# A change to a kernel

A Trainium2 kernel in Tile for eight cores. Each change is traced through the code before it is run; then its result is given, and at the end why.

## The inputs

From the reference program:

~~~python
kernel_name = 'mk_hybrid_d1_jaxref_r8_ef69be'
~~~

The reference program's inputs, by name, type and shape, before any split over the cores:

~~~text
L0_attn_a_hidden_states: bfloat16 [2, 1024, 256]
L0_attn_a_Wq: bfloat16 [256, 256]
L0_attn_a_bq: bfloat16 [256]
L0_attn_a_Wk: bfloat16 [256, 256]
L0_attn_a_bk: bfloat16 [256]
L0_attn_a_Wv: bfloat16 [256, 256]
L0_attn_a_bv: bfloat16 [256]
L0_attn_a_Wo: bfloat16 [256, 256]
L0_attn_a_bo: bfloat16 [256]
L0_attn_b_wq: bfloat16 [256, 256]
L0_attn_b_wk: bfloat16 [256, 64]
L0_attn_b_wv: bfloat16 [256, 64]
L0_attn_b_wo: bfloat16 [256, 256]
L0_ffn_w_gate: bfloat16 [256, 1024]
L0_ffn_w_up: bfloat16 [256, 1024]
L0_ffn_w_down: bfloat16 [1024, 256]
~~~

## The kernel

This version passes the check below.

~~~python
from contextlib import ExitStack, nullcontext
import ml_dtypes
import numpy as np
from concourse import bass, mybir
from concourse.libnrt import (
    PhysicalAddress,
    get_dma_mask_from_physical,
    logical_to_physical_core_id,
)
F32 = mybir.dt.float32
BF16 = mybir.dt.bfloat16
F16 = mybir.dt.float16
I32 = mybir.dt.int32
AF = mybir.ActivationFunctionType
OP = mybir.AluOpType
ENG = mybir.EngineType
P = 128
D = 256
H = 32
HD = 8
EPS = 1e-5
SCALE = 1.0 / float(np.sqrt(8.0))
GROUPS = [list(range(8))]
KVW = 208
def input_shard_spec():
    return {"L0_attn_a_hidden_states": ("core_a", None, None)}
def _peer(arm, rank):
    base = arm.logical - arm.logical % 8
    me = int(arm) % 128
    ph = logical_to_physical_core_id(base + rank, arm.node_id_4, trn_type="TRN2") % 128
    return PhysicalAddress.from_phys(ph), get_dma_mask_from_physical(me, ph)
def _split_engines(masks):
    n = 16 // len(masks)
    taken, out = 0, []
    for m in masks:
        free = [e for e in range(16) if (m & ~taken) >> e & 1][:n]
        assert len(free) == n
        s = sum(1 << e for e in free)
        taken |= s
        out.append(s)
    return out, n
def kernel(tc, ins, outs):
    nc = tc.nc
    V, A, G, T, S = nc.vector, nc.scalar, nc.gpsimd, nc.tensor, nc.sync
    x_in = ins["L0_attn_a_hidden_states"]
    out = outs[0]
    bf = ml_dtypes.bfloat16
    j = np.arange(P)[:, None]
    i = np.arange(P)[None, :]
    eye = np.eye(P, dtype=np.float32)
    negd0 = np.where(j < i, -1e10, 0.0).astype(np.float32)
    keep0 = (j >= i).astype(np.float32)
    keep1 = (j < i).astype(np.float32)
    c_tab = nc.inline_tensor(np.concatenate([eye, negd0, keep0, keep1], axis=1).astype(bf), name="ctab")
    c_eyeh = nc.inline_tensor(eye.astype(np.float16), name="eyeh")
    keepw = np.stack([keep1 if (k % 4) > 0 else np.ones_like(keep1) for k in range(8)]).astype(bf)
    c_keepw = nc.inline_tensor(keepw, name="keepw")
    blk = (np.arange(P)[:, None] // HD == np.arange(16)[None, :]).astype(bf)
    c_blk = nc.inline_tensor(blk, name="blk")
    jrow = np.tile(np.repeat(3 - np.arange(4), 64), 2).reshape(1, 512)
    c_j = nc.inline_tensor(np.ascontiguousarray(np.broadcast_to(jrow, (P, 512)).astype(np.int32)), name="jtab")
    with ExitStack() as es:
        cp = es.enter_context(tc.sbuf_pool(name="const", bufs=1))
        wp = es.enter_context(tc.sbuf_pool(name="work", bufs=2))
        pp = es.enter_context(tc.sbuf_pool(name="probs", bufs=4))
        ps_s = es.enter_context(tc.psum_pool(name="ps_s", bufs=2))
        ps_m = es.enter_context(tc.psum_pool(name="ps_m", bufs=2))
        ps_pv = es.enter_context(tc.psum_pool(name="ps_pv", bufs=2))
        pid = S.partition_id()
        xt = cp.tile([P, 8, D], BF16, name="xt")
        xrows = x_in[0]
        def load_x(s):
            base = ((pid + s) % 4) * 256
            S.dma_start(
                out=xt[:, 2 * s : 2 * s + 2, :],
                in_=xrows[bass.ds(base, 256), :].rearrange("(t p) f -> p t f", p=P),
            )
        def load_w(eng, name, cols):
            t = cp.tile([P, 2, cols], BF16, name="w_" + name)
            eng.dma_start(out=t[:], in_=ins[name].rearrange("(k p) c -> p k c", p=P))
            return t
        def load_col(eng, name):
            t = cp.tile([P, 2], BF16, name="c_" + name)
            with nc.allow_non_contiguous_dma(reason="bias columns"):
                eng.dma_start(out=t[:], in_=ins[name].rearrange("(k p) -> p k", p=P))
            return t
        def load_row(eng, name):
            t = cp.tile([P, D], BF16, name="r_" + name)
            eng.dma_start(out=t[:], in_=ins[name][:].partition_broadcast(P))
            return t
        blkm = cp.tile([P, 16], BF16, name="blkm")
        A.dma_start(out=blkm[:], in_=c_blk[:, :])
        wq = load_w(A, "L0_attn_a_Wq", D)
        load_x(0)
        identh_t = cp.tile([P, P], F16, name="identh")
        S.dma_start(out=identh_t[:], in_=c_eyeh[:, :])
        identh = identh_t[:]
        wk = load_w(S, "L0_attn_a_Wk", D)
        bqc = load_col(S, "L0_attn_a_bq")
        bkc = load_col(S, "L0_attn_a_bk")
        wv = load_w(S, "L0_attn_a_Wv", D)
        bvb = load_row(S, "L0_attn_a_bv")
        load_x(1)
        load_x(2)
        load_x(3)
        xh = cp.tile([64, 4, D], BF16, name="xh")
        S.dma_start(out=xh[:], in_=xrows[bass.ds((pid % 4) * 256, 256), :].rearrange("(a p) f -> p a f", p=64))
        bob = load_row(S, "L0_attn_a_bo")
        wg = load_w(S, "L0_ffn_w_gate", 1024)
        wu = load_w(S, "L0_ffn_w_up", 1024)
        wd = cp.tile([P, 2, 4, D], BF16, name="wd")
        S.dma_start(out=wd[:], in_=ins["L0_ffn_w_down"].rearrange("(g p j) c -> p g j c", g=2, p=P))
        jt = cp.tile([P, 512], I32, name="jt")
        S.dma_start(out=jt[:], in_=c_j[:, :])
        wqb0 = load_w(S, "L0_attn_b_wq", D)
        wkb0 = load_w(S, "L0_attn_b_wk", 64)
        wvb = load_w(S, "L0_attn_b_wv", 64)
        ct = cp.tile([P, 4, P], BF16, name="ct")
        S.dma_start(out=ct[:], in_=c_tab[:, :].rearrange("p (a f) -> p a f", a=4))
        ident, nd0, kp0, kp1 = (ct[:, a, :] for a in range(4))
        kpw_t = cp.tile([P, P], BF16, name="kpw_t")
        S.dma_start(out=kpw_t[:], in_=c_keepw[bass.ds(pid, 1), :, :].rearrange("o p f -> (o p) f"))
        woh = cp.tile([P, 2, D], BF16, name="woh")
        wobh = cp.tile([P, 2, D], BF16, name="wobh")
        woa_v = ins["L0_attn_a_Wo"].rearrange("(k i d) n -> i k d n", i=2, d=8)
        wob_v = ins["L0_attn_b_wo"].rearrange("(v c i d) n -> c i v d n", v=8, c=2, i=2)
        for i2 in range(2):
            for c2 in range(2):
                S.dma_start(out=woh[c2 * 64 : c2 * 64 + 64, i2, :], in_=woa_v[i2, c2 * 8 : c2 * 8 + 8])
                S.dma_start(out=wobh[c2 * 64 : c2 * 64 + 64, i2, :], in_=wob_v[c2, i2])
        mhalf = cp.tile([P, 1], F32, name="mhalf")
        G.memset(mhalf[:], -0.5)
        epst = cp.tile([P, 1], F32, name="epst")
        V.memset(epst[:], EPS)
        warm = cp.tile([P, 1], F32, name="warm")
        A.activation(warm[:], epst[:], AF.Sqrt)
        msk = cp.tile([P, 16, 64], BF16, name="msk")
        V.tensor_copy(msk[:], blkm[:].unsqueeze(2).to_broadcast([P, 16, 64]))
        def evac_T(src, n, dst=None, tag="xnT"):
            pst = ps_m.tile([P, 2, n], F16, name="ps_t", tag="m")
            for c in range(2):
                T.transpose(pst[:, c, :], src[:, c * P : (c + 1) * P], identh[0:n, 0:n])
            if dst is None:
                dst = wp.tile([P, 2, n], F16, name="xT", tag=tag + str(n))[:]
            V.tensor_copy(dst, pst[:])
            return dst
        def stats(xa, n):
            st = wp.tile([n, 6], F32, name="st", tag="st")
            V.bn_stats(st[:], xa)
            mv = wp.tile([n, 2], F32, name="mv", tag="mv")
            V.bn_aggr(mv[:], st[:])
            return mv
        def rstd_pool(mv, n):
            ve = wp.tile([n, 1], F32, name="ve", tag="ve")
            V.tensor_scalar(ve[:], mv[:, 1:2], EPS, None, OP.add)
            r = wp.tile([n, 1], F32, name="r", tag="r")
            G.tensor_tensor(r[:], ve[:], mhalf[0:n, :], OP.pow)
            return r
        def rstd_act(mv, n):
            sd = wp.tile([n, 1], F32, name="sd", tag="sd")
            A.activation(sd[:], mv[:, 1:2], AF.Sqrt, bias=epst[:])
            r = wp.tile([n, 1], F32, name="ra", tag="ra")
            V.reciprocal(r[:], sd[:])
            return r
        def normed(xa, mv, r, n):
            xn = wp.tile([n, D], F16, name="xn", tag="xn")
            V.tensor_scalar(xn[:], xa, mv[:, 0:1], r[:], OP.subtract, OP.mult)
            return xn[:]
        KT = [cp.tile([P, 8, P], BF16, name="KT%d" % c) for c in range(2)]
        VA = cp.tile([P, 8, H, 9], BF16, name="VA")
        QB = [[cp.tile([P, 16, P], BF16, name="QB%d%d" % (h, c)) for c in range(2)] for h in range(2)]
        xbo = cp.tile([64, 4, D], F32, name="xbo")
        def expand_q(dst, q, tok):
            V.tensor_tensor(dst[:, :, tok], q[:, tok].unsqueeze(1).to_broadcast([P, 16, 64]), msk[:], OP.mult)
        HALF = (slice(0, 64), slice(64, P))
        def proj_q(t, xnT, c, eng):
            psq = ps_m.tile([P, P], F32, name="psq", tag="m")
            for kt in range(2):
                T.matmul(psq[:], wq[:, kt, c * P : (c + 1) * P], xnT[:, kt, :], start=kt == 0, stop=kt == 1)
            qs = wp.tile([P, P], BF16, name="qs", tag="qs")
            if eng is A:
                A.activation(qs[:], psq[:], AF.Identity, bias=bqf[:, c : c + 1])
            else:
                V.tensor_scalar(qs[:], psq[:], bqf[:, c : c + 1], None, OP.add)
            return qs
        def proj_k(t, xnT, cs):
            psk = ps_m.tile([P, 2, P], F32, name="psk", tag="m")
            for c in cs:
                for kt in range(2):
                    T.matmul(psk[:, c, :], wk[:, kt, c * P : (c + 1) * P], xnT[:, kt, :],
                             start=kt == 0, stop=kt == 1)
                V.tensor_scalar(KT[c][:, t, :], psk[:, c, :], bkf[:, c : c + 1], None, OP.add)
        def proj_v(t, xnT):
            psv = ps_m.tile([P, D], F32, name="psv", tag="m")
            for kt in range(2):
                T.matmul(psv[:], xnT[:, kt, :], wv[:, kt, :], start=kt == 0, stop=kt == 1)
            V.tensor_tensor(VA[:, t, :, 0:8], psv[:].rearrange("p (h d) -> p h d", d=8),
                            bvb[:].rearrange("p (h d) -> p h d", d=8), OP.add)
        bqf = cp.tile([P, 2], F32, name="bqf")
        bkf = cp.tile([P, 2], F32, name="bkf")
        def scores(u):
            sp = ps_s.tile([P, 1024], F32, name="sp", tag="s")
            neg = u["neg"]
            for b in range(2):
                q = u["q"](b)
                dst = sp[:, b * 512 : b * 512 + 512]
                if len(q.shape) == 3:
                    qdst = dst.rearrange("p (h t) -> p h t", h=q.shape[1])
                else:
                    qdst = dst.rearrange("p (v h t) -> p v h t", v=q.shape[1], h=q.shape[2])
                T.matmul(qdst, u["kt"], q, start=True, stop=neg is None)
                if neg is not None:
                    T.matmul(dst.rearrange("p (h t) -> p h t", t=64), ident,
                             neg.unsqueeze(1).to_broadcast([P, 8, 64]), start=False, stop=True)
            u["pr"] = pp.tile([P, 1024], BF16, name="pr", tag="p")
            A.activation(u["pr"][:], sp[:], AF.Exp, scale=SCALE)
            if u["keep"] is not None:
                pr3 = u["pr"][:].rearrange("p (h t) -> p h t", t=64)
                V.tensor_tensor(pr3, pr3, u["keep"].unsqueeze(1).to_broadcast([P, 16, 64]), OP.mult)
        def weigh(u):
            for k in range(8):
                T.matmul(u["out"](k), u["pr"][:, k * P : (k + 1) * P], u["v"](k),
                         start=u["first"] and k == 0, stop=u["last"], skip_group_check=True)
        pending = []
        chains = []
        def advance(done=False):
            for ch in list(chains):
                for _ in ch:
                    if not done:
                        break
                else:
                    chains.remove(ch)
        def push(u, lag=2):
            if u is not None:
                scores(u)
                pending.append(u)
            while len(pending) > (lag if u is not None else 0):
                w = pending.pop(0)
                weigh(w)
                if w["after"] is not None:
                    chains.append(w["after"]())
            advance(done=u is None)
        def attn_out(parts, w, xres):
            rl = wp.tile([P, 16], F32, name="rlh", tag="rlh")
            cx = wp.tile([P, 16, 8], F16, name="cxh", tag="cxh")
            for sl, pv in parts:
                V.reciprocal(rl[sl, :], pv[:, :, 8])
            for sl, pv in parts:
                V.tensor_tensor(cx[sl], pv[:, :, 0:8], rl[sl, :].unsqueeze(2).to_broadcast([pv.shape[0], 16, 8]), OP.mult)
            yield
            pst = ps_m.tile([P, P], F16, name="ps_c", tag="m")
            T.transpose(pst[:], cx[:].rearrange("p h d -> p (h d)"), identh)
            cT = wp.tile([P, P], F16, name="cTh", tag="cTh")
            V.tensor_copy(cT[:], pst[:])
            yield
            pso = ps_m.tile([64, D], F32, name="pso", tag="m")
            for i2 in range(2):
                T.matmul(pso[:], cT[:, i2 * 64 : i2 * 64 + 64], w[:, i2, :], start=i2 == 0, stop=i2 == 1)
            x1 = wp.tile([64, D], F32, name="x1", tag="x1", bufs=4)
            V.tensor_tensor(x1[:], pso[:], xres, OP.add)
            return x1
        def ln_T(x1, dst=None):
            mv = stats(x1, 64)
            r = rstd_pool(mv, 64)
            xn = normed(x1, mv, r, 64)
            yield
            yield
            return evac_T(xn, 64, dst)
        wg4 = wg[:].rearrange("p k (g q j) -> p k g j q", g=2, j=4)
        wu4 = wu[:].rearrange("p k (g q j) -> p k g j q", g=2, j=4)
        def ffn(x1, dst, silu=False):
            hT = yield from ln_T(x1)
            pg = ps_m.tile([P, 2, 4, 64], F32, name="pg", tag="m")
            pu = ps_m.tile([P, 2, 4, 64], F32, name="pu", tag="m")
            fl = lambda t: t[:].rearrange("p g j q -> p (g j q)")
            new = lambda name, dt=F32: wp.tile([P, 2, 4, 64], dt, name=name, tag=name)
            ga = new("ga")
            for dst_ps, w4 in ((pg, wg4), (pu, wu4)):
                for g in range(2):
                    yield
                    for jj in range(4):
                        for kt in range(2):
                            T.matmul(dst_ps[:, g, jj, :], w4[:, kt, g, jj, :], hT[:, kt, :],
                                     start=kt == 0, stop=kt == 1)
                if dst_ps is pg:
                    if silu:
                        A.activation(fl(ga), fl(pg), AF.Silu)
                    else:
                        th = new("th")
                        A.activation(fl(th), fl(pg), AF.Tanh, scale=0.5)
                        V.scalar_tensor_tensor(fl(ga), fl(th), 1.0, fl(pg), OP.add, OP.mult)
            hh = new("hh")
            V.tensor_tensor(fl(hh), fl(ga), fl(pu), OP.mult)
            ke = new("ke", I32)
            V.scalar_tensor_tensor(fl(ke), fl(hh).bitcast(I32), 0x7FFFFFFC, jt[:], OP.bitwise_and, OP.bitwise_or)
            kf = ke[:].bitcast(F32)
            mx = wp.tile([P, 2, 2, 64], F32, name="mx", tag="mx")
            V.tensor_tensor(mx[:], kf[:, :, 0:2, :], kf[:, :, 2:4, :], OP.max)
            mn = wp.tile([P, 2, 2, 64], F32, name="mn", tag="mn")
            V.tensor_tensor(mn[:], kf[:, :, 0:2, :], kf[:, :, 2:4, :], OP.min)
            lo = wp.tile([P, 3, 2, 64], F32, name="lo", tag="lo")
            V.tensor_tensor(lo[:, 0], mx[:, :, 0, :], mx[:, :, 1, :], OP.min)
            V.tensor_tensor(lo[:, 1], mn[:, :, 0, :], mn[:, :, 1, :], OP.max)
            V.tensor_tensor(lo[:, 2], lo[:, 0], lo[:, 1], OP.max)
            mk = new("mk")
            V.tensor_tensor(mk[:], kf, lo[:, 2].unsqueeze(2).to_broadcast([P, 2, 4, 64]), OP.is_ge)
            hb = new("hb", BF16)
            V.tensor_tensor(fl(hb), fl(hh), fl(mk), OP.mult)
            for _ in range(5):
                yield
            pd = ps_m.tile([64, D], F32, name="pd", tag="m")
            for g in range(2):
                for jj in range(4):
                    T.matmul(pd[:], hb[:, g, jj, :], wd[:, g, jj, :],
                             start=g == 0 and jj == 0, stop=g == 1 and jj == 3)
                    if jj % 2 == 1 and (g, jj) != (1, 3):
                        yield
            if silu:
                V.tensor_tensor(dst, pd[:], x1, OP.add)
            else:
                V.scalar_tensor_tensor(dst, pd[:], 0.5, x1, OP.mult, OP.add)
        mv0 = stats(xt[:, 0, :], P)
        r0 = rstd_act(mv0, P)
        xT0 = evac_T(normed(xt[:, 0, :], mv0, r0, P), P)
        mv1 = stats(xt[:, 1, :], P)
        r1 = rstd_act(mv1, P)
        V.tensor_copy(bqf[:], bqc[:])
        V.tensor_copy(bkf[:], bkc[:])
        for c in range(2):
            qs0 = proj_q(0, xT0, c, A)
            proj_k(0, xT0, (c,))
            expand_q(QB[0][c], qs0, HALF[0])
            expand_q(QB[0][c], qs0, HALF[1])
        V.memset(VA[:, 0, :, 8:9], 1.0)
        proj_v(0, xT0)
        V.memset(VA[:, 1:8, :, 8:9], 1.0)
        tile_T = {}
        def prep(t):
            mv, r = (mv1, r1) if t == 1 else (None, None)
            if mv is None:
                mv = stats(xt[:, t, :], P)
                r = rstd_pool(mv, P)
            xT = evac_T(normed(xt[:, t, :], mv, r, P), P, tag="xnT1" if t == 1 else "xnT")
            tile_T[t] = xT
            proj_k(t, xT, (0, 1))
            proj_v(t, xT)
        prep(1)
        wqb = cp.tile([P, 2, 2, P], BF16, name="wqb")
        wkb = cp.tile([P, 2, P], BF16, name="wkb")
        kv_own = [cp.tile([P, KVW], BF16, name="kv_own%d" % h) for h in range(2)]
        kv_in = [cp.tile([P, 3, KVW], BF16, name="kv_in%d" % h) for h in range(2)]
        x2 = cp.tile([64, 4, D], F32, name="x2")
        XT2 = [cp.tile([P, 2, P], F16, name="XT2_%d" % h) for h in range(2)]
        QB2 = [[cp.tile([P, 16, P], BF16, name="QC%d%d" % (h, c)) for c in range(2)] for h in range(2)]
        gath = [cp.tile([64, 8, D], BF16, name="gath%d" % k) for k in range(4)]
        def prep_rest():
            for k in range(4):
                G.tensor_tensor(xbo[:, k, :], xh[:, k, :], bob[0:64, :], OP.add)
            for kt in range(2):
                for t in range(2):
                    G.tensor_copy(
                        wqb[:, kt, t, :].rearrange("p (i v d) -> p i v d", i=2, d=8),
                        wqb0[:, kt, :].rearrange("p (v t i d) -> p t i v d", t=2, i=2, d=8)[:, t],
                    )
            for u in range(2):
                G.tensor_copy(wkb[:, :, u * 64 : u * 64 + 64], wkb0[:])
            for h in range(2):
                G.memset(kv_own[h][:], 1.0)
            for gt in gath:
                G.memset(gt[:], 0.0)
        def exchange_kv(h):
            with tc.collective(replica_groups=GROUPS, shared_outs=[kv_in[h][:]], sems=1, alternate_barrier_sems=True) as cc:
                for arm in tc.SwitchCoreId([ENG.Pool], n=128):
                    me = arm.logical % 8
                    b, r = me // 4, me % 4
                    peers = [(s, _peer(arm, b * 4 + (r - s) % 4)) for s in (1, 2, 3)]
                    masks, n = _split_engines([m for _, (_, m) in peers])
                    cc.remote_dma_fused([
                        bass.RemoteDMATransfer(
                            dma_engine_mask=mk, srcs=[kv_own[h][:]],
                            dsts=[bass.Dst(kv_in[h][:, s - 1, :], rid=pa.rid, pnc=pa.pnc, write_sem=cc.sems[0].sem)],
                            alu_op=bass.HOSTGEN_ALU_COPY,
                        )
                        for (s, (pa, _)), mk in zip(peers, masks)
                    ])
                cc.wait_inc(cc.sems[0], 3 * n, acquire=[kv_in[h][:]])
        def send_out(h, src):
            with tc.collective(replica_groups=GROUPS, shared_outs=[gath[h][:]], sems=1, alternate_barrier_sems=True) as cc:
                for arm in tc.SwitchCoreId([ENG.Pool], n=128):
                    me = arm.logical % 8
                    pa, mask = _peer(arm, 0)
                    cc.remote_dma_fused([
                        bass.RemoteDMATransfer(
                            dma_engine_mask=mask, srcs=[src],
                            dsts=[bass.Dst(gath[h][:, me, :], rid=pa.rid, pnc=pa.pnc, write_sem=cc.sems[0].sem)],
                            alu_op=bass.HOSTGEN_ALU_COPY,
                        )
                    ])
                    if me == 0:
                        base = arm.logical - me
                        n = 0
                        for rr in range(8):
                            phs = logical_to_physical_core_id(base + rr, arm.node_id_4, trn_type="TRN2") % 128
                            n += bin(get_dma_mask_from_physical(phs, int(arm) % 128)).count("1")
                        cc.wait_inc(cc.sems[0], n, acquire=[gath[h][:]])
            ov = out[:, :, :].flatten().rearrange("(k p f) -> p k f", k=8, p=256)
            S.dma_start(out=ov[h * 64 : h * 64 + 64], in_=gath[h][:])
        def kv_b(h):
            xT = XT2[h]
            ps = ps_m.tile([P, 512], F32, name="pskv", tag="m")
            for kt in range(2):
                T.matmul(ps[:, 0:P], wkb[:, kt, :], xT[:, kt, :], start=kt == 0, stop=kt == 1)
            for kt in range(2):
                T.matmul(ps[:, P : P + 64], xT[:, kt, :], wvb[:, kt, :], start=kt == 0, stop=kt == 1)
            V.tensor_copy(kv_own[h][:, 0:P], ps[:, 0:P])
            V.tensor_copy(kv_own[h][:, P : P + 72].rearrange("p (v e) -> p v e", e=9)[:, :, 0:8],
                          ps[:, P : P + 64].rearrange("p (v d) -> p v d", d=8))
            exchange_kv(h)
        def q_b(k):
            h, tok = k // 2, HALF[k % 2]
            psq = ps_m.tile([P, 2, 64], F32, name="psq2", tag="m")
            for c in range(2):
                for kt in range(2):
                    T.matmul(psq[:, c, :], wqb[:, kt, c, :], XT2[h][:, kt, tok], start=kt == 0, stop=kt == 1)
            qs = wp.tile([P, 2, 64], BF16, name="qs2", tag="qs2")
            V.tensor_copy(qs[:], psq[:])
            for c in range(2):
                V.tensor_tensor(QB2[h][c][:, :, tok], qs[:, c, :].unsqueeze(1).to_broadcast([P, 16, 64]), msk[:], OP.mult)
        def units_a(k, t, pv):
            h, tok = k // 2, HALF[k % 2]
            for c in range(2):
                yield dict(
                    q=lambda b, c=c: QB[h][c][:, b * 8 : b * 8 + 8, tok],
                    kt=KT[c][:, t, :],
                    v=lambda j, c=c: VA[:, t, c * 16 + 2 * j : c * 16 + 2 * j + 2, :].rearrange("p h e -> p (h e)"),
                    out=lambda j, c=c: pv[:, c * 8 + j, :],
                    first=t == 0 and c == 0, last=t == 7, neg=None, keep=None,
                    after=(lambda: after_a(k, pv)) if t == 7 and c == 1 else None,
                )
        def after_a(k, pv):
            h, tok = k // 2, HALF[k % 2]
            x1 = yield from attn_out([(HALF[0], pv[0:64, :, 0:9]), (HALF[1], pv[64:P, :, 9:18])], woh, xbo[:, k, :])
            yield from ffn(x1[:], x2[:, k, :])
            yield from ln_T(x2[:, k, :], XT2[h][:, :, tok])
            yield
            if k % 2 == 1:
                kv_b(h)
                yield
            q_b(k)
        def new_pv():
            return ps_pv.tile([P, 16, 18], F32, name="pv", tag="pv")
        pva = [new_pv(), new_pv()]
        for t in range(4):
            prep(t + 2)
            for k in range(2):
                for u in units_a(k, t, pva[k]):
                    push(u)
        prep(6)
        prep(7)
        prep_rest()
        for k in range(2):
            if k == 1:
                for c in range(2):
                    qs1 = proj_q(1, tile_T[1], c, V)
                    expand_q(QB[1][c], qs1, HALF[0])
                    expand_q(QB[1][c], qs1, HALF[1])
            for t in range(4, 8):
                for u in units_a(k, t, pva[k]):
                    push(u)
        for k in range(2, 4):
            pv = new_pv()
            for t in range(8):
                for u in units_a(k, t, pv):
                    push(u)
        pvb = [ps_pv.tile([P, 2, 16, 9], F32, name="pvb%d" % h, tag="pv") for h in range(2)]
        def units_b(k, kh, slot, first, last):
            h, tok = k // 2, HALF[k % 2]
            src = kv_own[kh][:] if slot == 0 else kv_in[kh][:, slot - 1, :]
            va = src[:, P : P + 72].rearrange("p (v e) -> p v e", e=9)
            keep = None
            if slot == 0 and kh <= h:
                keep = (kp0 if kh == h else kp1)[:, tok]
            elif slot == 3 and h == 0 and kh == 1:
                keep = kpw_t[:, tok]
            neg = None
            if k == 0 and kh == 0 and slot == 0:
                neg, keep = nd0[:, tok], None
            for c in range(2):
                qv = QB2[h][c][:].rearrange("p (i v) t -> p v i t", i=2)
                yield dict(
                    q=lambda b, qv=qv: qv[:, b * 4 : b * 4 + 4, :, tok],
                    kt=src[:, 0:P], v=lambda j: va[:, j, :],
                    out=lambda j, c=c: pvb[h][:, k % 2, c * 8 + j, :],
                    first=first and c == 0, last=last, neg=neg, keep=keep,
                    after=(lambda: after_b(k)) if last and c == 1 else None,
                )
        def after_b(k):
            x3 = yield from attn_out([(slice(0, P), pvb[k // 2][:, k % 2])], wobh, x2[:, k, :])
            ob = wp.tile([64, D], BF16, name="ob", tag="ob")
            yield from ffn(x3[:], ob[:], silu=k == 3)
            send_out(k, ob[:])
        started = set()
        for k, kh in ((0, 0), (1, 0), (2, 0), (0, 1), (1, 1), (2, 1), (3, 0), (3, 1)):
            for n, slot in enumerate((1, 2, 3, 0) if kh == 0 else (0, 1, 2, 3)):
                for u in units_b(k, kh, slot, k // 2 not in started, kh == 1 and n == 3):
                    push(u)
                started.add(k // 2)
        push(None)
~~~

## The check

Each version is built for the chip and then run in the instruction-level simulator with its race detector on. The run must end, and the outputs must be finite and agree with the reference within bounds. A version can fail by a data race, a semaphore race, a deadlock, NaN or inf, wrong values, a read of memory that it has not written, or a refusal by the build. The simulator fills memory that was never written with NaN and refuses most reads of bytes that still belong to an earlier tile. Tile gives a tile its slot at its first write; tiles of one tag take their slots in the order in which the code first writes them, while other ready work may be reordered; a deadlock over slots is found when the kernel is built. The race detector takes semaphore waits and drains, with what follows from them, as order. Queue order serves between TensorE's matmuls and transposes, except in the row-tile case below; on another engine it does not order a compute instruction's write after an earlier compute instruction's read, whatever the distance. It also counts as data races, when nothing orders them, two engines on one PSUM bank and 32-partition quadrant, reads included; two matmuls from different row tiles of one tiling mode into one bank and quadrant; and two Pool instructions in which different Q7 cores both read or both write the same 16 partitions, the cores being counted from each operand's start partition. A wait on an engine's compute instruction covers its earlier compute instructions. Most reads of SBUF or PSUM bytes last written under another tensor's name are refused, padding included.

## Change 1, to the kernel above

~~~diff
--- before.py
+++ after.py
@@ -136,14 +136,21 @@
         A.activation(warm[:], epst[:], AF.Sqrt)
         msk = cp.tile([P, 16, 64], BF16, name="msk")
         V.tensor_copy(msk[:], blkm[:].unsqueeze(2).to_broadcast([P, 16, 64]))
-        def evac_T(src, n, dst=None, tag="xnT"):
-            pst = ps_m.tile([P, 2, n], F16, name="ps_t", tag="m")
+        def evac_T(src, n=P, dst=None, tag="xnT"):
+            pst = ps_m.tile([P, 2, P], F16, name="ps_t", tag="m")
             for c in range(2):
-                T.transpose(pst[:, c, :], src[:, c * P : (c + 1) * P], identh[0:n, 0:n])
+                T.transpose(pst[:, c, :], src[:, c * P : (c + 1) * P], identh)
             if dst is None:
                 dst = wp.tile([P, 2, n], F16, name="xT", tag=tag + str(n))[:]
-            V.tensor_copy(dst, pst[:])
+            V.tensor_copy(dst, pst[:, :, 0:n])
             return dst
+        xn_pad = [cp.tile([P, D], F16, name="xn_pad%d" % k) for k in range(3)]
+        cT_pad = [cp.tile([P, 192], F16, name="cT_pad%d" % k) for k in range(2)]
+        hb_pad = [cp.tile([P, 9 * 64], BF16, name="hb_pad%d" % k) for k in range(2)]
+        turn = {"xn": 0, "cT": 0, "hb": 0}
+        def padded(kind, tiles):
+            turn[kind] += 1
+            return tiles[turn[kind] % len(tiles)]
         def stats(xa, n):
             st = wp.tile([n, 6], F32, name="st", tag="st")
             V.bn_stats(st[:], xa)
@@ -163,8 +170,8 @@
             V.reciprocal(r[:], sd[:])
             return r
         def normed(xa, mv, r, n):
-            xn = wp.tile([n, D], F16, name="xn", tag="xn")
-            V.tensor_scalar(xn[:], xa, mv[:, 0:1], r[:], OP.subtract, OP.mult)
+            xn = wp.tile([P, D], F16, name="xn", tag="xn") if n == P else padded("xn", xn_pad)
+            V.tensor_scalar(xn[0:n], xa, mv[:, 0:1], r[:], OP.subtract, OP.mult)
             return xn[:]
         KT = [cp.tile([P, 8, P], BF16, name="KT%d" % c) for c in range(2)]
         VA = cp.tile([P, 8, H, 9], BF16, name="VA")
@@ -224,12 +231,16 @@
         pending = []
         chains = []
         def advance(done=False):
+            room = 300
             for ch in list(chains):
-                for _ in ch:
+                while done or ch[1] <= room:
+                    room -= ch[1]
+                    ch[1] = next(ch[0], None)
+                    if ch[1] is None:
+                        chains.remove(ch)
+                        break
                     if not done:
                         break
-                else:
-                    chains.remove(ch)
         def push(u, lag=2):
             if u is not None:
                 scores(u)
@@ -238,7 +249,7 @@
                 w = pending.pop(0)
                 weigh(w)
                 if w["after"] is not None:
-                    chains.append(w["after"]())
+                    chains.append([w["after"](), 0])
             advance(done=u is None)
         def attn_out(parts, w, xres):
             rl = wp.tile([P, 16], F32, name="rlh", tag="rlh")
@@ -247,24 +258,25 @@
                 V.reciprocal(rl[sl, :], pv[:, :, 8])
             for sl, pv in parts:
                 V.tensor_tensor(cx[sl], pv[:, :, 0:8], rl[sl, :].unsqueeze(2).to_broadcast([pv.shape[0], 16, 8]), OP.mult)
-            yield
+            yield 70
             pst = ps_m.tile([P, P], F16, name="ps_c", tag="m")
             T.transpose(pst[:], cx[:].rearrange("p h d -> p (h d)"), identh)
-            cT = wp.tile([P, P], F16, name="cTh", tag="cTh")
-            V.tensor_copy(cT[:], pst[:])
-            yield
-            pso = ps_m.tile([64, D], F32, name="pso", tag="m")
+            cT = padded("cT", cT_pad)
+            V.tensor_copy(cT[:, 0:P], pst[:])
+            yield 260
+            pso = ps_m.tile([P, D], F32, name="pso", tag="m")
             for i2 in range(2):
-                T.matmul(pso[:], cT[:, i2 * 64 : i2 * 64 + 64], w[:, i2, :], start=i2 == 0, stop=i2 == 1)
+                T.matmul(pso[:], cT[:, i2 * 64 : i2 * 64 + P], w[:, i2, :], start=i2 == 0, stop=i2 == 1)
             x1 = wp.tile([64, D], F32, name="x1", tag="x1", bufs=4)
-            V.tensor_tensor(x1[:], pso[:], xres, OP.add)
+            V.tensor_tensor(x1[:], pso[0:64], xres, OP.add)
             return x1
         def ln_T(x1, dst=None):
             mv = stats(x1, 64)
             r = rstd_pool(mv, 64)
             xn = normed(x1, mv, r, 64)
-            yield
-            yield
+            yield 0
+            yield 0
+            yield 130
             return evac_T(xn, 64, dst)
         wg4 = wg[:].rearrange("p k (g q j) -> p k g j q", g=2, j=4)
         wu4 = wu[:].rearrange("p k (g q j) -> p k g j q", g=2, j=4)
@@ -277,7 +289,7 @@
             ga = new("ga")
             for dst_ps, w4 in ((pg, wg4), (pu, wu4)):
                 for g in range(2):
-                    yield
+                    yield 260
                     for jj in range(4):
                         for kt in range(2):
                             T.matmul(dst_ps[:, g, jj, :], w4[:, kt, g, jj, :], hT[:, kt, :],
@@ -304,21 +316,19 @@
             V.tensor_tensor(lo[:, 2], lo[:, 0], lo[:, 1], OP.max)
             mk = new("mk")
             V.tensor_tensor(mk[:], kf, lo[:, 2].unsqueeze(2).to_broadcast([P, 2, 4, 64]), OP.is_ge)
-            hb = new("hb", BF16)
-            V.tensor_tensor(fl(hb), fl(hh), fl(mk), OP.mult)
+            hb = padded("hb", hb_pad)
+            V.tensor_tensor(hb[:, 0:512], fl(hh), fl(mk), OP.mult)
             for _ in range(5):
-                yield
-            pd = ps_m.tile([64, D], F32, name="pd", tag="m")
-            for g in range(2):
-                for jj in range(4):
-                    T.matmul(pd[:], hb[:, g, jj, :], wd[:, g, jj, :],
-                             start=g == 0 and jj == 0, stop=g == 1 and jj == 3)
-                    if jj % 2 == 1 and (g, jj) != (1, 3):
-                        yield
+                yield 0
+            pd = ps_m.tile([P, D], F32, name="pd", tag="m")
+            for m in range(8):
+                if m % 2 == 0:
+                    yield 260
+                T.matmul(pd[:], hb[:, m * 64 : m * 64 + P], wd[:, m // 4, m % 4, :], start=m == 0, stop=m == 7)
             if silu:
-                V.tensor_tensor(dst, pd[:], x1, OP.add)
+                V.tensor_tensor(dst, pd[0:64], x1, OP.add)
             else:
-                V.scalar_tensor_tensor(dst, pd[:], 0.5, x1, OP.mult, OP.add)
+                V.scalar_tensor_tensor(dst, pd[0:64], 0.5, x1, OP.mult, OP.add)
         mv0 = stats(xt[:, 0, :], P)
         r0 = rstd_act(mv0, P)
         xT0 = evac_T(normed(xt[:, 0, :], mv0, r0, P), P)
@@ -366,6 +376,11 @@
                 G.tensor_copy(wkb[:, :, u * 64 : u * 64 + 64], wkb0[:])
             for h in range(2):
                 G.memset(kv_own[h][:], 1.0)
+            for k in range(3):
+                G.memset(xn_pad[k][64:P, :], 0.0)
+            for k in range(2):
+                G.memset(cT_pad[k][:, P:], 0.0)
+                G.memset(hb_pad[k][:, 512:], 0.0)
             for gt in gath:
                 G.memset(gt[:], 0.0)
         def exchange_kv(h):
@@ -442,10 +457,10 @@
             x1 = yield from attn_out([(HALF[0], pv[0:64, :, 0:9]), (HALF[1], pv[64:P, :, 9:18])], woh, xbo[:, k, :])
             yield from ffn(x1[:], x2[:, k, :])
             yield from ln_T(x2[:, k, :], XT2[h][:, :, tok])
-            yield
             if k % 2 == 1:
+                yield 200
                 kv_b(h)
-                yield
+            yield 130
             q_b(k)
         def new_pv():
             return ps_pv.tile([P, 16, 18], F32, name="pv", tag="pv")
~~~

### Trace

1. The hunks in order.
 - `evac_T`: `pst` becomes [P, 2, P], the transposes use the full `identh`, and the copy takes `pst[:, :, 0:n]`.
 - New const tiles: `xn_pad` ×3, `cT_pad` ×2 (192 wide), `hb_pad` ×2 (576 wide), rotated by `padded`.
 - `normed`: at n=64 it writes rows 0:64 of a padded tile.
 - `advance`: a budget `room = 300` per push; each chain carries its next cost.
 - `push`: chains become `[generator, 0]`.
 - `attn_out`, `ln_T`, `ffn`: costs on the yields, one more yield in `ln_T`, one more around `pd`; the `pso` and `pd` tiles grow to 128 rows.
 - `prep_rest`: Pool memsets of the pads.
 - `after_a`: costs 200 before `kv_b` and 130 before `q_b`.

2. Shapes. `pst` is 2×128×2 = 512 bytes, `pso` and `pd` 1 KiB each: one PSUM bank apiece. `cT[:, i2*64 : i2*64+P]` ends at 64+128 = 192. `hb[:, m*64 : m*64+P]` at m=7 ends at 448+128 = 576. Both fit. Output rows 64..127 take neighbouring columns or zeros, and only `pso[0:64]` and `pd[0:64]` are read. The index `wd[:, m // 4, m % 4, :]` visits (g, jj) in the old order. Start is at m=0 and stop at m=7, so the accumulation group is intact.

3. Are the pads written before their first read? `xn_pad[k][64:P, :]`, `cT_pad[k][:, P:]` and `hb_pad[k][:, 512:]` are memset in `prep_rest()`. That call is before the first unit with `t == 7`, hence before any chain. Columns 0:P and 0:512 and rows 0:64 are written by VectorE ahead of each use. Closed. Growth is about 3×512 + 2×384 + 2×1152 = 4.6 KB per partition, less the removed slots.

4. The Pool memset of `xn_pad[k][64:P]` starts at partition 64, so its cores 0..3 cover partitions that cores 4..7 cover in neighbouring memsets. The bytes are in different tiles. Whether the detector requires common bytes is not stated outright; this stays a secondary doubt.

5. Now the pacing. Each chain makes at most one step per push (`if not done: break`), and only when its cost fits what older chains left of 300. Number the pushes from the first unit of the second k=0 phase: k=0 is 0..7, k=1 8..15, k=2 16..31, k=3 32..47. The b-phase gives 8 pushes per (k, kh): (0,0) 48..55, (1,0) 56..63, (2,0) 64..71, (0,1) 72..79. With lag 2, the last unit of k=0 (push 7) is weighed at push 9. The chains start at pushes 9, 17, 33 and 49.

6. Step costs of an `after_a` chain: s1 0, s2 70, s3 260, s4 0, s5 0, s6 130, s7–s10 260 each, s11–s15 0 each, s16–s19 260 each, s20 0, s21 0, s22 130. For odd k, s23 (200) is `kv_b` and s24 (130) is `q_b`. For even k, s23 (130) is `q_b`.

7. Chain 0, always oldest: s1 at push 9, s10 at 18, s15 at 23, s19 at 27, s22 at 30, s23 at 31. Chain 1 starts at 17: s1 fits the 40 left over. At 18 its cost of 70 does not fit 40. It runs s2–s6 at 19–23 beside chain 0's zero steps. It is blocked at 24–27 (260 against 40), runs s7 and s8 at 28 and 29, and is blocked at 30 and 31 (260 against 170). Then s9 at 32, s10 at 33, s15 at 38, s19 at 42, s22 at 45, `kv_b(0)` at 46, `q_b(1)` at 47.

8. Is half 0 in time? The first unit of (0,0) reads `kv_in[0]` in `scores` at push 48. `exchange_kv(0)` was traced at push 46, so it precedes that read by two pushes. Closed for half 0.

9. Chain 2 starts at 33 (s1). s2–s6 run at 34–38; it is blocked 39–42; s7 and s8 run at 43 and 44; it is blocked 45–47 by costs 130, 200 and 130. s9 is at 48, s10 at 49, s15 at 54, s19 at 58, s22 at 61, and `q_b(2)` at 62, ahead of (2,0) at 64. Closed.

10. Chain 3 starts at 49 (s1). s2–s6 run at 50–54; it is blocked 55–58; s7 and s8 run at 59 and 60; it is blocked at 61 and 62. Then s9 is at 63, s10 at 64, s11–s15 at 65–69, s16–s19 at 70–73, s20 at 74, s21 at 75, s22 at 76, and s23, which is `kv_b(1)` with `exchange_kv(1)`, at push 77.

11. Does anything read half 1 before push 77's `advance`? `units_b(0, 1, ...)` occupies pushes 72..79 with slots `(0, 1, 2, 3)`, two pushes per slot. `push` calls `scores(u)` before `advance`. Pushes 72 and 73 read `kv_own[1][:, 0:P]`, at that point holding only `G.memset(kv_own[h][:], 1.0)`: finite but wrong keys. Pushes 74 and 75 read `kv_in[1][:, 0, :]`, and 76 and 77 read `kv_in[1][:, 1, :]` in `T.matmul(qdst, u["kt"], q, ...)`. The only writer of `kv_in[1]` is `exchange_kv(1)`, traced later in push 77, and no memset covers `kv_in`. Tile derives read-after-write edges from the order in which accesses are written, so these reads have no writer to wait for.

12. Was the old pacing safe? Without a budget, `kv_b` was step 20 of chain 3, which falls at push 49+19 = 68, before 72. The new version has three more yields, which alone would give push 71, just in time. The blocked pushes 55–58, 61 and 62 add six, giving 77. So the miss comes from the budget and is certain, since it is fixed when the code is traced.

13. Remaining places. The `hb_pad` rotation: chain 1 writes at 33 and reads to 42, chain 2 writes at 49, so no tile is overwritten before its reads are traced. The `xn_pad` uses overlap at most two deep over three tiles. In `advance`, a finished chain is removed and the loop breaks before its None cost is compared.

14. Weighing. Scores on slots 1 and 2 of half 1 read `kv_in[1]` before any write to it in program order; the slot-0 reads of the 1.0 fill would give wrong values, but those only show at the output. NaN from the unwritten bytes is another face of the same fault. The forecast is a refused read of never-written memory.

Verdict before the run: it reads memory that it has not written, or goes out of bounds (chance of passing: 5 in 100).

### Result

The version read memory that it had not written, or went out of bounds.

~~~text
concourse.bass_interp.WorkerFailure: Worker process crashed during simulation: 1 (exit code 1), 2 (exit code 1), 3 (exit code 1), 4 (exit code 1), 5 (exit code 1), 6 (exit code 1), 7 (exit code 1), 8 (exit code 1)
Worker 1 raised RuntimeError: Attempt to read data for sbuf tensor kv_in1_268 (id: 68) accessed memory that's uninitialized
(The other workers' errors are in this exception's `raised`, and on stderr.)
~~~

## Trying a fix

Steps 10 to 12: kv_in1 is kv_in[1], read from push 74 while room = 300 delays exchange_kv(1) to 77; 520 admits two 260 steps and restores 71. Separately, step 4's memset at partition 64 puts Pool cores 0 to 3 on cores 4 to 7's partitions; the patch also starts it at 0.

~~~diff
--- before.py
+++ after.py
@@ -232,5 +232,5 @@
         chains = []
         def advance(done=False):
-            room = 300
+            room = 520
             for ch in list(chains):
                 while done or ch[1] <= room:
@@ -378,5 +378,5 @@
                 G.memset(kv_own[h][:], 1.0)
             for k in range(3):
-                G.memset(xn_pad[k][64:P, :], 0.0)
+                G.memset(xn_pad[k][:], 0.0)
             for k in range(2):
                 G.memset(cT_pad[k][:, P:], 0.0)
~~~

With at most two chains alive in the first phase, nothing is blocked: chain 3, begun at push 49, reaches step 23 at 71, one push before half 1 is read. The margin is a single push, but fixed at tracing. Three later chains overlap near push 97; each holds at most one ps_m tile across a yield, and the budget still delays the third. No space is added. A hidden race or slot fault is the remaining risk. Chance of passing: 86 in 100.

The patched version passed the check.

The run confirms that the read of `kv_in[1]` now has its writer traced first; the patched version was not run on a chip. Raising `room` cures the fault but gives up part of the pacing: two 260 steps share a push, and before push 72 no chain is held. By the code, draining the chains ahead of the first `kh == 1` units would also trace `kv_b(1)` in time. The memset hunk was changed together with `room`, so this pass does not show that it was needed.

## Why change 1 failed

Tile derives a read's wait from writes already traced. `cc.wait_inc(..., acquire=[kv_in[h][:]])` likewise holds only accesses written later, so it cannot protect a score traced ahead of it. Before the change no budget held a chain, and `kv_b(1)` came four pushes ahead of its first reader.

A chip would be harmed: by the code, these scores use bytes whose reads nothing orders after the peers' writes, and slot 0 uses keys still at the memset 1.0. Not run on a chip.

The trace in hindsight. The forecast was right. Steps 10 and 11 decided it, and they hold.

The first result settles step 14's choice between refused read and NaN. The patched version changed step 4's memset together with `room`, so its pass does not show whether the check would have objected. The second fault, slot 0 reading `kv_own[1]` while it holds 1.0, is gone too, since `kv_b(1)` is traced at push 71 and that slot is first read at 72. That margin is one push, fixed at tracing.

To carry over. Where a change alters how interleaved generators are paced, count the push at which each producer step is traced, blocked turns included, and compare it with the first push that reads that buffer. Of the accesses of a receive buffer, an acquire on it holds only those written after it.
